# A change to a kernel

A Trainium2 kernel in raw Bass. Each change is traced through the code before it is run; then its result is given, and at the end why.

## The inputs

From the reference program:

~~~python
kernel_name = 'mk_conv_attn_hybrid_d2_conv_nchw256_r2_6672eb'
~~~

The reference program's inputs, by name, type and shape:

~~~text
x: float32 [8, 128, 32, 32]
L0_conv_Wq: float32 [64, 128]
L0_conv_bq: float32 [64]
L0_conv_Wk: float32 [64, 128]
L0_conv_bk: float32 [64]
L0_conv_Wv: float32 [64, 128]
L0_conv_bv: float32 [64]
L0_conv_Wo: float32 [128, 64]
L0_conv_bo: float32 [128]
L1_attn_W_in: float32 [584, 128]
L1_attn_conv_w: float32 [320, 4]
L1_attn_conv_b: float32 [320]
L1_attn_dt_bias: float32 [8]
L1_attn_A_log: float32 [8]
L1_attn_Dp: float32 [8]
L1_attn_gnorm_w: float32 [256]
L1_attn_norm_w: float32 [128]
L1_attn_W_out: float32 [128, 256]
L1_ffn_router_w: float32 [8, 128]
L1_ffn_w1: float32 [8, 128, 128]
L1_ffn_b1: float32 [8, 128]
L1_ffn_w2: float32 [8, 128, 128]
L1_ffn_b2: float32 [8, 128]
~~~

## The kernel

This version passes the check below. Parts that the changes do not touch are left out, as marked.

~~~python
from contextlib import ExitStack
import concourse.bass as bass
from concourse import mybir
ALU = mybir.AluOpType
ACT = mybir.ActivationFunctionType
F32 = mybir.dt.float32
F32R = mybir.dt.float32r
AX_X = mybir.AxisListType.X
AX_XY = mybir.AxisListType.XY
P = 128
# ... lines 11 to 17 stand in the diff
    DV = wv.shape[1]
    NT = N // P
    GN_EPS = 1e-5
    R = N // DV
    QSCALE = DK ** -0.5
    DI = wout.shape[1] * P
    NH = dt_bias.shape[1]
    HD = DI // NH
    DS = 32
    DCONV = conv_w.shape[2]
    LN_EPS = 1e-5
    DVE_FRONT_STEPS = 17
    F32_EPS = 2.0 ** -23
    GN2_EPS = 1e-5
    NE = w1.shape[1]
    EXPERT_STEPS = 15
    with ExitStack() as ctx:
        def sb(name, shape, dt=F32):
            return ctx.enter_context(nc.sbuf_tensor(name, shape, dt))
        def sem(name):
            return ctx.enter_context(nc.semaphore(name))
        ps = ctx.enter_context(nc.psum_tensor("ps", [P, 8, BANK], F32))
        w_qk = sb("w_qk", [P, 2 * DK])
        b_qk = sb("b_qk", [P, 1])
        w_v = sb("w_v", [P, DV])
        b_v = sb("b_v", [P, DV])
        w_o = sb("w_o", [P, P])
        b_o = sb("b_o", [P, 1])
        id_f = sb("id_f", [P, P])
        neg_half = sb("neg_half", [P, 2 * NT])
        neg_one = sb("neg_one", [P, NT])
        X = sb("X", [P, B, N])
        gst = sb("gst", [P, B, 2, 6])
        gmv = sb("gmv", [P, B, 2])
        gE = sb("gE", [P, B, 2])
        gm = sb("gm", [P, B, 2])
        gvar = sb("gvar", [P, B])
        grs = sb("grs", [P, B])
        w_zh = sb("w_zh", [P, DI + NH], F32R)
        w_zl = sb("w_zl", [P, DI + NH], F32R)
        w_xh = sb("w_xh", [P, 3, P], F32R)
        w_xl = sb("w_xl", [P, 3, P], F32R)
        n_w = sb("n_w", [P, 1])
        cw = sb("cw", [P, 3, DCONV])
        cb = sb("cb", [P, 3])
        dtb = sb("dtb", [P, NH])
        a_neg = sb("a_neg", [P, NH])
        dsk = sb("dsk", [P, NH])
        w_out = sb("w_out", [P, 2, P])
# ... lines 67 to 76 stand in the diff
            return A.enter_context(nc.sbuf_tensor(name, shape, dt))
        def msb(name, shape, dt=F32):
            return M.enter_context(nc.sbuf_tensor(name, shape, dt))
        q_a, q_b, k_a, v_st = [asb("q_a0", [P, N], F32R)], [asb("q_b0", [P, N], F32R)], [asb("k_a0", [P, N], F32R)], \
            [asb("v_st0", [P, NT, 2 * DV], F32R)]
        xn = asb("xn", [P, N])
        v_f = asb("v_f", [P, NT, DV])
        q_a.append(asb("q_a1", [P, N], F32R))
        q_b.append(asb("q_b1", [P, N], F32R))
        k_a.append(asb("k_a1", [P, N], F32R))
        v_st.append(asb("v_st1", [P, NT, 2 * DV], F32R))
        probs = asb("probs", [P, 2, N])
        pt_h = asb("pt_h", [P, NT, N], F32R)
        pt_l = asb("pt_l", [P, NT, N], F32R)
        nmax = asb("nmax", [P, NT])
        rsum = [asb(f"rsum{u}", [P, NT]) for u in range(2)]
        rinv = asb("rinv", [P, NT])
        o_t = asb("o_t", [P, N])
# ... lines 95 to 102 stand in the diff
        xc = msb("xc", [P, N])
        xt = msb("xt", [P, NT, P])
        xh = msb("xh", [P, N], F32R)
        xl = msb("xl", [P, N], F32R)
        bst = msb("bst", [P, NT, 6])
        bmv = msb("bmv", [P, NT, 2])
        bve = msb("bve", [P, 2, NT])
        nmean = msb("nmean", [P, NT])
        rs = msb("rs", [P, 2, NT])
        rp1 = msb("rp1", [P, NT])
        rnb = msb("rnb", [P, 2, NT])
        res = [msb("res0", [P, NT, P])]
        cacc = msb("cacc", [P, 3, N])
        xst = msb("xst", [P, 2, N])
        b_t = msb("b_t", [DS, N])
        dtr = msb("dtr", [P, NT, NH])
# ... lines 119 to 127 left out
        zs = [msb(f"zs{u}", [P, 2, N]) for u in range(2)]
        c_t = [msb(f"c_t{u}", [DS, N]) for u in range(2)]
        b_tok = [msb(f"b_tok{u}", [P, NT, DS]) for u in range(2)]
        g_sb = [msb(f"g_sb{u}", [P, NT, P]) for u in range(2)]
# ... lines 132 to 137 left out
        dcy = [msb(f"dcy{u}", [P, NH, P]) for u in range(2)]
        mix = dcy
# ... lines 140 to 146 left out
        sqt = msb("sqt", [P, 2, N])
        sve = msb("sve", [P, NT])
        srs = msb("srs", [P, NT])
        y_t = msb("y_t", [P, 2, N])
        M.close()
        E = ExitStack()
        def esb(name, shape, dt=F32):
            return E.enter_context(nc.sbuf_tensor(name, shape, dt))
# ... lines 155 to 159 left out
        b2_f = esb("b2_f", [NT * NE, N])
# ... lines 161 to 170 left out
        acc, uh, ul = [esb("acc0", [P, NT, P])], [esb("uh0", [P, N], F32R)], [esb("ul0", [P, N], F32R)]
# ... lines 172 to 186 left out
        uh.append(esb("uh1", [P, N], F32R))
        ul.append(esb("ul1", [P, N], F32R))
        hid = [esb(f"hid{u}", [P, BANK]) for u in range(2)]
        o_ch = [esb(f"o_ch{u}", [P, N]) for u in range(2)]
# ... lines 191 to 193 left out
        consts_set = sem("consts_set")
# ... lines 195 to 274 left out
        m_inner_ready = sem("m_inner_ready")
        m_rows_read = sem("m_rows_read")
        m_skip_ready = sem("m_skip_ready")
        m_decay_product = sem("m_decay_product")
        m_decay_ready = sem("m_decay_ready")
        m_mix_ready = sem("m_mix_ready")
# ... lines 281 to 295 left out
        m_carried_skip_ready = sem("m_carried_skip_ready")
        m_gated_ready = sem("m_gated_ready")
        m_squares_summed = sem("m_squares_summed")
        m_dt_copied = sem("m_dt_copied")
        a_exp_ready = sem("a_exp_ready")
        m_softplus_step = sem("m_softplus_step")
        m_factors_ready = sem("m_factors_ready")
        m_wend_ready = sem("m_wend_ready")
        attention_done = sem("attention_done")
        stat_groups = [(0, 1), (1, 2), (2, B)]
        S = [ps[:, 0:2, :], ps[:, 2:4, :]]
        T = ps[:, 4:6, :]
        O = ps[:, 6:8, :]
        lo_banks, hi_banks = ps[:, 0:2, :], ps[:, 2:4, :]
        cum_dram = nc.dram_tensor("cum_dram", (2, 2, NT * NH, P), F32, kind="Internal").ap()
        block = ctx.enter_context(nc.Block())
# ... lines 312 to 318 stand in the diff
            with engine.Fori(0, B // 2 - 1) as i:
                for odd in range(2):
                    body(2 * i + (1 + odd), 1 - odd, False, False)
            body(B - 1, 1, False, True)
        def by_picture(b, banks):
            return O if isinstance(b, int) and b == 0 else banks
        def attended(engine, body):
            body(0, 0, True, False)
            with engine.Fori(0, B // 2 - 1) as i:
                for odd in range(2):
                    body(2 * i + (1 + odd), 1 - odd, False, False)
            body(B - 1, 1, False, True)
        @block.sync
        def _(sp):
            for b in range(B):
                sp.dma_start(X[:, b, :], x[b]).then_inc(picture_loaded, 16)
# ... lines 335 to 340 left out
            sp.dma_start(cst_f[:, 0, :], sel_rows).then_inc(mamba_weights_loaded, 16)
            sp.dma_start(cst_f[:, 1, :], head_rows).then_inc(mamba_weights_loaded, 16)
            def decay_rows(b, u, first, last):
# ... lines 344 to 351 left out
                for part in range(2):
# ... lines 353 to 355 left out
                    r0 = 2 * NT + NH * part
                    sp.dma_start(lhs_c[u][r0:r0 + NH].bitcast(F32), rows).then_inc(m_rows_read, 16)
                sp.wait_ge(m_rows_read, 64 * (b + 1))
                sp.sem_inc(wait_carrier, 1)
            scanned(sp, decay_rows)
            sp.wait_ge(m_inner_ready, B)
            sp.wait_ge(m_x_updated, B - 1)
            sp.sem_inc(out_free, 2)
            for dst, src in expert_loads:
                sp.dma_start(dst[:], src).then_inc(e_weights_loaded, 16)
            with sp.Fori(0, B // 2) as i:
                for u in range(2):
                    b = 2 * i + u
                    sp.wait_ge(e_out_ready, b + 1)
                    sp.dma_start(out[b], o_ch[u][:]).then_inc(out_stored, 16)
                    sp.wait_ge(out_stored, 16 * (b + 1))
                    sp.sem_inc(out_free, 1)
        @block.gpsimd
        def _(pool):
            nc.gpsimd.memset(neg_one[:], -1.0)
            nc.gpsimd.memset(neg_half[:], -0.5).then_inc(consts_set, 1)
            pool.wait_ge(consts_set, 1)
            for n, (b0, b1) in enumerate(stat_groups):
                pool.wait_ge(var_ready, n + 1)
                nc.gpsimd.tensor_tensor(grs[:, b0:b1], gvar[:, b0:b1], neg_half[:, b0:b1],
                                        ALU.pow).then_inc(rstd_ready, 1)
            def heads(t):
                return t.rearrange("p (h d) -> p h d", h=NH)
            def per_head(t):
                return t.rearrange("p (h o) -> p h o", o=1).to_broadcast([t.shape[0], NH, HD])
            def norms(b, u):
                pool.wait_ge(m_var_ready, b + 1)
                nc.gpsimd.tensor_tensor(rs[:], bve[:], neg_half[:, 0:2 * NT].rearrange("p (n t) -> p n t", n=2),
                                        ALU.pow).then_inc(m_rstd_ready, 1)
                pool.wait_ge(m_rstd_ready, b + 1)
                nc.gpsimd.tensor_tensor(rp1[:], rs[:, 0, :], ones_f[:, 0:NT], ALU.add)
                nc.gpsimd.tensor_tensor(rnb[:], rs[:], nmean[:].rearrange("p (o t) -> p o t", o=1).to_broadcast([P, 2, NT]),
                                        ALU.mult).then_inc(m_scales_ready, 1)
            def operands(b, u, c, first):
# ... lines 395 to 397 left out
                nc.gpsimd.tensor_tensor(heads(xw[c % 2][:]), heads(xs[u][:, c, :]), per_head(wend[u][:, c, :]),
                                        ALU.mult).then_inc(m_xw_ready, 1)
                nc.gpsimd.tensor_tensor(heads(xdt[c % 2][:]), heads(xs[u][:, c, :]), per_head(dts[u][:, c, :]),
                                        ALU.mult).then_inc(m_xdt_ready, 1)
                nc.gpsimd.tensor_tensor(heads(xsk[c % 2][:]), heads(xs[u][:, c, :]), per_head(dsk[:, :]),
                                        ALU.mult).then_inc(m_skip_ready, 1)
            def with_skip(b, c):
                pool.wait_ge(m_skip_ready, NT * b + c + 1)
                pool.wait_ge(m_carried_ready, (NT - 1) * b + c)
                nc.gpsimd.tensor_tensor(yo2[c % 2][:], yof[c % 2][:], xsk[c % 2][:],
                                        ALU.add).then_inc(m_carried_skip_ready, 1)
# ... lines 409 to 417 left out
            def scan(b, u, first, last):
                for c in range(NT):
# ... lines 420 to 423 left out
                    if c < NT - 2:
                        pool.wait_ge(m_state_ready, (NT - 1) * b + c + 1)
                        nc.gpsimd.tensor_tensor(heads(sdec[:]), heads(state[(c + 1) % 2][:]),
                                                per_head(eo[u][0:DS, 2, NH * (c + 1):NH * (c + 2)]),
                                                ALU.mult).then_inc(m_state_decayed, 1)
# ... lines 429 to 439 left out
            def norm(b, u):
# ... lines 441 to 443 left out
                nc.gpsimd.tensor_tensor(enb[:], ers[:], emv[:, :, 0], ALU.mult).then_inc(e_shift_ready, 1)
                pool.wait_ge(e_shift_ready, 2 * b + 1)
                nc.gpsimd.tensor_tensor(enb[:], enb[:], neg_one[:], ALU.mult).then_inc(e_shift_ready, 1)
# ... lines 447 to 462 left out
        def _(pe):
            def group_means(n):
                b0, b1 = stat_groups[n]
                pe.wait_ge(moments_ready, n + 1)
                nc.tensor.matmul(ps[:, 7, 2 * b0:2 * b1], gmean[:], gE[:, b0:b1, :].rearrange("p b s -> p (b s)"),
                                 start=True, stop=True).then_inc(groups_ready, 1)
            def scores(b, u, j, start=False):
                if not (start and j < 2):
                    pe.wait_ge(probs_ready, NT * b + j - 1)
                for h in range(2):
                    o = S[j % 2][:, h, :]
                    kk = k_a[u][:, h * BANK:(h + 1) * BANK]
# ... lines 475 to 477 left out
            def projections(b):
# ... lines 479 to 481 left out
                for h in range(2):
                    last = nc.tensor.matmul(O[:, h, :], w_qk[:], xn[:, h * BANK:(h + 1) * BANK], start=True, stop=True)
# ... lines 484 to 490 left out
            def turn(b, j, start):
                pe.wait_ge(probs_ready, NT * b + j + 1)
                for h in range(2):
                    if not (start and j == 0):
                        pe.wait_ge(probs_low_ready, 2 * (NT * b + j - 1) + h + 1)
                    for k in range(4):
                        last = nc.tensor.transpose(T[:, h, k * P:(k + 1) * P],
                                                   probs[:, j % 2, (4 * h + k) * P:(4 * h + k + 1) * P], id_f[:])
                    last.then_inc(probs_turned, 1)
            def pv(b, u, h, quarter):
# ... lines 501 to 504 left out
                for k in range(2 * quarter, 2 * quarter + 2):
                    for part in (pt_h, pt_l):
                        last = nc.tensor.matmul(O[:, h, :], v_st[u][:, k, :], part[:, k, h * BANK:(h + 1) * BANK],
# ... lines 508 to 563 left out
            def cols(banks, t, w):
                q = BANK // w
# ... lines 566 to 570 left out
            def group(b, u, g, h):
# ... lines 572 to 578 left out
                r = slice(h * BANK, (h + 1) * BANK)
                last = split((hi_banks, lo_banks, hi_banks)[g][:, h, :], (w_xh[:, g, :], w_xl[:, g, :]),
# ... lines 581 to 583 left out
            def turn_in(b):
# ... lines 585 to 587 left out
                for t in range(NT):
                    last = nc.tensor.transpose(cols(by_picture(b, lo_banks), t, P), xc[:, t * P:(t + 1) * P], id_f[:])
                last.then_inc(m_tokens_turned, 1)
            def turn_normed(b, u):
# ... lines 592 to 594 left out
                else:
                    pe.wait_ge(m_inner_ready, b)
                if not isinstance(b, int) or b > 1:
                    pe.wait_ge(m_x_updated, b - 1)
                for t in range(NT):
                    last = nc.tensor.transpose(cols(by_picture(b, hi_banks), t, P), xt[:, t, :], id_f[:])
# ... lines 601 to 608 left out
            def gates(b, u, g, h):
# ... lines 610 to 615 left out
                r = slice(h * BANK, (h + 1) * BANK)
                c = slice(g * P, (g + 1) * P)
                last = split((lo_banks, hi_banks)[g][:, h, :], (w_zh[:, c], w_zl[:, c]), (xh[:, r], xl[:, r]))
                if h == 1:
                    last.then_inc(m_z_product, 1)
            def turn_x(b, u, g):
                pe.wait_ge(m_silu_ready, 3 * b + g + 1)
                pe.wait_ge(m_z_ready, 2 * b + g + 1)
                for t in range(NT):
                    last = nc.tensor.transpose(cols((lo_banks, hi_banks)[g], t, P), xst[:, g, t * P:(t + 1) * P], id_f[:])
                last.then_inc(m_x_turned, 1)
            def cumulate(b, u):
                pe.wait_ge(m_dt_ready, b + 1)
                pe.wait_ge(m_conv_ready, 3 * b + 2)
                nc.tensor.matmul(lo_banks[:, 0, 0:64], tri_f[:], dec_a[:], start=True, stop=True)
                nc.tensor.matmul(lo_banks[:, 0, 64:128], ones_f[:], dec_a[:], start=True, stop=True)
                nc.tensor.matmul(lo_banks[0:64, 1, 0:P], dec_a[:], tri_f[:], start=True,
                                 stop=True).then_inc(m_cumulated, 1)
            def turn_b(b, u):
                pe.wait_ge(m_silu_ready, 3 * b + 3)
                pe.wait_ge(m_x_gathered, 3 * b + 1)
                pe.sem_inc(wait_carrier, 1)
                for t in range(NT):
                    last = nc.tensor.transpose(lo_banks[:, 0, t * DS:(t + 1) * DS], b_t[:, t * P:(t + 1) * P],
                                               id_f[0:DS, 0:DS])
                last.then_inc(m_x_turned, 1)
            def inner_products(b, u):
                pe.wait_ge(m_x_gathered, 3 * b + 2)
                for t in range(NT):
                    r = slice(t * P, (t + 1) * P)
                    last = nc.tensor.matmul(cols(hi_banks, t, P), b_t[:, r], c_t[u][:, r], start=True, stop=True)
                last.then_inc(m_inner_product, 1)
            def decay(b, u, c, first=False):
                if c == 0:
                    pe.wait_ge(m_rows_read, 64 * (b + 1))
# ... lines 651 to 661 stand in the diff
                if c == 0:
                    pe.wait_ge(m_x_gathered, 3 * b + 3)
                    if not first:
                        pe.wait_ge(m_carried_ready, (NT - 1) * b)
                else:
                    pe.wait_ge(m_state_ready, (NT - 1) * b + c)
                    if c >= 2:
                        pe.wait_ge(m_carried_ready, (NT - 1) * b + c - 1)
                nc.tensor.matmul(ps[0:DS, 7, 0:DI], b_tok[u][:, c, :], xw[c % 2][:], start=True,
                                 stop=True).then_inc(m_state_product, 1)
            def sum_of_squares(b, c):
                pe.wait_ge(m_square_ready, NT * b + c + 1)
                for g in range(2):
                    last = nc.tensor.matmul(ps[:, 6, DI + c:DI + c + 1], sqt[:, g, c * P:(c + 1) * P], ones_f[:, 0:1],
                                            start=(g == 0), stop=(g == 1))
                if c == NT - 1:
                    last.then_inc(m_squares_summed, 1)
            def out_product(b):
                pe.wait_ge(m_gated_ready, NT * b + NT)
                if not isinstance(b, int) or b < B - 1:
                    pe.wait_ge(m_inner_ready, b + 2)
                for c in range(NT):
                    for g in range(2):
                        last = nc.tensor.matmul(cols(hi_banks, c, P), y_t[:, g, c * P:(c + 1) * P], w_out[:, g, :],
                                                start=(g == 0), stop=(g == 1))
                last.then_inc(m_out_product, 1)
            def scan(b, u, first, last):
                for c in range(NT):
# ... lines 690 to 700 left out
                    if c >= 1:
# ... lines 702 to 704 left out
                        nc.tensor.matmul(ps[:, 7, DI:2 * DI], c_t[u][:, c * P:(c + 1) * P], state[c % 2][:],
                                         start=True, stop=True).then_inc(m_carried_product, 1)
                    if not last:
                        pieces(b + 1, 1 - u, c - 0.25)
                    if c + 1 < NT:
                        decay(b, u, c + 1)
                    if not last:
                        pieces(b + 1, 1 - u, c)
                    if c >= 1 or not first:
                        pe.wait_ge(m_gated_ready, NT * b + c)
                    if c == 0 and not first:
                        pe.wait_ge(m_square_mean_ready, b)
                    if c >= 2:
                        sum_of_squares(b, c - 2)
                    pe.wait_ge(m_mix_ready, NT * b + c + 1)
                    pe.wait_ge(m_xdt_ready, NT * b + c + 1)
                    for g in range(2):
                        for q in range(4):
# ... lines 723 to 738 stand in the diff
                    elif c == 3:
                        pe.wait_ge(m_x_gathered, 3 * B)
                        turn_tokens(0)
                    elif c == 4:
                        pe.wait_ge(e_weights_split, 1)
                        pe.wait_ge(m_x_updated, B - 1)
                        logits(0, 0)
                    elif c == 6:
                        turn_weights(0, 0)
                    elif c == 7:
                        second_biases(0)
            pe_parts = [(turn_normed, (), 1.5), (group, (0, 0), 3), (group, (0, 1), 3), (steps, (), 3),
                        (group, (1, 0), 3.5), (group, (1, 1), 3.5), (group, (2, 0), 4.5),
                        (group, (2, 1), 4.5), (cumulate, (), 5), (gates, (0, 0), 6), (gates, (0, 1), 6),
                        (gates, (1, 0), 6), (gates, (1, 1), 6), (turn_x, (0,), 6), (turn_x, (1,), 6),
                        (turn_b, (), 6.75), (inner_products, (), 7.5)]
            def pieces(b, u, slot):
                for part, of, at in pe_parts:
                    if at == slot:
                        part(b, u, *of)
            Y_BANKS = [(3, 6, 7)[n % 3] for n in range(2 * NE - 1)] + [6]
            def expert(b, u, n):
# ... lines 761 to 764 left out
                r = slice(h * BANK, (h + 1) * BANK)
                split(ps[:, 4 + n % 2, :], (w1_h[:, e, :], w1_l[:, e, :]),
                      (uh[u][:, r], ul[u][:, r])).then_inc(e_hidden_product, 1)
            def second(b, n, first):
# ... lines 769 to 775 left out
                for t in range(4):
                    last = nc.tensor.matmul(ps[:, Y_BANKS[n], t * P:(t + 1) * P], hid[n % 2][:, t * P:(t + 1) * P],
                                            w2_f[:, e, :], start=True, stop=True)
                last.then_inc(e_second_product, 1)
            def turn_tokens(b):
# ... lines 781 to 785 left out
                for t in range(NT):
                    last = nc.tensor.transpose(cols(lo_banks, t, P), un[:, t, :], id_f[:])
                last.then_inc(e_turned, 1)
            def logits(b, u):
# ... lines 790 to 792 left out
                for t in range(NT):
                    r = slice(t * P, (t + 1) * P)
                    last = split(ps[:, 2, t * NE:(t + 1) * NE], (uh[u][:, r], ul[u][:, r]), (rw_h[:], rw_l[:]))
                last.then_inc(e_logits, 1)
            def turn_weights(b, u):
                pe.wait_ge(e_gates_ready, b + 1)
                pe.sem_inc(wait_carrier, 1)
                nc.tensor.transpose(ps[0:NT * NE, 2, P:2 * P], comb[u][:].rearrange("p t e -> p (t e)"),
                                    id_f[:]).then_inc(e_gates_turned, 1)
            def second_biases(b):
                pe.wait_ge(e_gates_copied, b + 1)
                for h in range(2):
                    last = nc.tensor.matmul(lo_banks[:, h, :], comb_t[:], b2_f[:, h * BANK:(h + 1) * BANK],
                                            start=True, stop=True)
                last.then_inc(e_bias_product, 1)
            def turn_out(b, u):
# ... lines 809 to 811 left out
                for t in range(NT):
                    done = nc.tensor.transpose(cols(lo_banks, t, P), acc[u][:, t, :], id_f[:])
                done.then_inc(e_sum_turned, 1)
# ... lines 815 to 863 left out
        def _(act):
# ... lines 865 to 935 left out
            def high(b, u):
                act.wait_ge(m_normed_turned, b + 1)
                nc.scalar.activation(two(xh[:]), by_picture(b, hi_banks), ACT.Copy).then_inc(m_xh_ready, 1)
            def tap(b, u, g):
                banks = (hi_banks, lo_banks, hi_banks)[g]
# ... lines 941 to 947 left out
            def silus(b, u):
                for g in range(2):
                    act.wait_ge(m_z_product, 3 * b + 2 + g)
                    nc.scalar.activation(two(zs[u][:, g, :]), (lo_banks, hi_banks)[g], ACT.Silu).then_inc(m_z_ready, 1)
# ... lines 952 to 963 left out
            def gather_x(b, u):
                for g in range(2):
                    act.wait_ge(m_x_turned, 3 * b + g + 1)
                    nc.scalar.activation(xs[u][:, :, g * P:(g + 1) * P].rearrange("p (a t) c -> p a t c", a=2),
                                         (lo_banks, hi_banks)[g].rearrange("p a (t c) -> p a t c", c=P),
# ... lines 969 to 980 left out
            def decays(b, c, first):
# ... lines 982 to 984 left out
                nc.scalar.activation(dcy[c % 2][:].rearrange("p (a h) t -> p a (h t)", a=2), ps[:, 4:6, :],
                                     ACT.Exp).then_inc(m_decay_ready, 1)
            def scan(b, u, first, last):
                for c in range(NT):
                    if c == 0:
                        if not last:
                            pieces(b + 1, 1 - u, c)
# ... lines 992 to 994 left out
                    if not last:
                        pieces(b + 1, 1 - u, c - 0.25)
# ... lines 997 to 1000 left out
                    if c >= 1 and not last:
                        pieces(b + 1, 1 - u, c)
                    if c >= 1:
                        square(b, c - 1)
                    if not last:
                        pieces(b + 1, 1 - u, c + 0.5)
# ... lines 1007 to 1016 left out
            def pieces(b, u, slot):
                for part, of, at in act_parts:
                    if at == slot:
                        part(b, u, *of)
# ... lines 1021 to 1035 left out
            def gelu(b, n):
# ... lines 1037 to 1039 left out
                nc.scalar.activation(hid[n % 2][:], ps[:, 4 + n % 2, :], ACT.Gelu,
# ... lines 1041 to 1078 left out
        def _(dve):
            def statistics(b):
                dve.wait_ge(picture_loaded, 16 * (b + 1))
                for h in range(2):
                    last = nc.vector.bn_stats(gst[:, b, h, :], X[:, b, h * BANK:(h + 1) * BANK])
# ... lines 1084 to 1091 left out
            def moments(n):
                b = slice(*stat_groups[n])
                nc.vector.tensor_copy(gE[:, b, 0], gmv[:, b, 0])
                link(nc.vector.tensor_tensor(gE[:, b, 1], gmv[:, b, 0], gmv[:, b, 0], ALU.mult))
                nc.vector.tensor_tensor(gE[:, b, 1], gE[:, b, 1], gmv[:, b, 1], ALU.add).then_inc(moments_ready, 1)
            def variances(n):
                b = slice(*stat_groups[n])
                dve.wait_ge(groups_ready, n + 1)
                means = ps[:, 7, 2 * b.start:2 * b.stop].rearrange("p (b s) -> p b s", s=2)
                link(nc.vector.tensor_copy(gm[:, b, :], means))
                link(nc.vector.tensor_tensor(gvar[:, b], gm[:, b, 0], gm[:, b, 0], ALU.mult))
                link(nc.vector.tensor_tensor(gvar[:, b], gm[:, b, 1], gvar[:, b], ALU.subtract))
                nc.vector.tensor_scalar(gvar[:, b], gvar[:, b], 0.0, GN_EPS, ALU.max, ALU.add).then_inc(var_ready, 1)
            def prepare_mamba():
                dve.wait_ge(mamba_weights_loaded, 16 * (len(loads) - 9 + 2))
                link(nc.vector.tensor_scalar(w_z[:], w_z[:], n_w[:, 0:1], None, ALU.mult))
                link(nc.vector.tensor_scalar(w_x[:], w_x[:], n_w[:, 0:1], None, ALU.mult))
                for g in range(2):
# ... lines 1110 to 1117 stand in the diff
                link(done)
                nc.vector.tensor_tensor(w_zl[:], w_z[:], w_zh[:].bitcast(F32), ALU.subtract)
                link(nc.vector.tensor_tensor(w_xl[:], w_x[:], w_xh[:].bitcast(F32), ALU.subtract))
                dve.wait_ge(a_exp_ready, 1)
                link(nc.vector.tensor_scalar(a_neg[:], a_neg[:], -1.0, None, ALU.mult))
            def normalize(b, n):
                dve.wait_ge(rstd_ready, n + 1)
                nc.vector.tensor_scalar(xn[:], X[:, b, :], gm[:, b, 0:1], grs[:, bass.ds(b, 1)],
                                        ALU.subtract, ALU.mult).then_inc(xn_ready, 1)
            def q_and_k(b, u):
                dve.wait_ge(qk_high_ready, 3 * b + 3)
                tq = O[0:DK].rearrange("p a (c r) -> p (a c) r", r=R)
                qh = q_a[u][0:DK].bitcast(F32).rearrange("p (r c) -> p c r", r=R)
                for dst, r0 in ((q_b[u], 0), (q_a[u], DK)):
                    nc.vector.scalar_tensor_tensor(dst[r0:r0 + DK].rearrange("p (r c) -> p c r", r=R), tq,
                                                   b_qk[0:DK, 0:1], qh, ALU.add, ALU.subtract).then_inc(qk_low_ready, 1)
                nc.vector.scalar_tensor_tensor(k_a[u][DK:2 * DK].rearrange("p (a n) -> p a n", a=2), O[DK:2 * DK],
                                               b_qk[DK:2 * DK, 0:1],
                                               k_a[u][0:DK].bitcast(F32).rearrange("p (a n) -> p a n", a=2),
                                               ALU.add, ALU.subtract).then_inc(qk_low_ready, 1)
            def v_parts(b, u):
                dve.wait_ge(v_product, b + 1)
                v_bias = b_v[:].rearrange("p (o v) -> p o v", o=1).to_broadcast([P, NT, DV])
# ... lines 1141 to 1155 left out
            def divide(b, u):
# ... lines 1157 to 1160 left out
                nc.vector.tensor_tensor(o_n[:], O[:, 0, :].rearrange("p (k v) -> p k v", v=DV),
                                        rinv[:].rearrange("p (k o) -> p k o", o=1).to_broadcast([P, NT, DV]),
                                        ALU.mult).then_inc(o_normed, 1)
# ... lines 1164 to 1218 left out
            def per_head(t, d=HD):
                return t.rearrange("p (h o) -> p h o", o=1).to_broadcast([t.shape[0], NH, d])
            def tile(t, banks=lo_banks):
                return banks[:, t // 4, (t % 4) * P:(t % 4 + 1) * P]
            def front(b, u):
# ... lines 1224 to 1230 left out
                def statistics():
# ... lines 1232 to 1239 left out
                    nc.vector.tensor_scalar(nmean[:], bmv[:, :, 0], -1.0, None, ALU.mult)
                    step(nc.vector.tensor_scalar(bve[:, 0, :], bmv[:, :, 1], LN_EPS, None, ALU.add))
                    nc.vector.scalar_tensor_tensor(bve[:, 1, :], bve[:, 0, :], F32_EPS, bmv[:, :, 1],
                                                   ALU.mult, ALU.add).then_inc(m_var_ready, 1)
                def low():
                    dve.wait_ge(m_xh_ready, b + 1)
                    nc.vector.tensor_tensor(two(xl[:]), by_picture(b, hi_banks), two(xh[:].bitcast(F32)),
                                            ALU.subtract).then_inc(m_xl_ready, 1)
                def conv(g, k):
                    rows = P if g < 2 else 2 * DS
                    banks = (hi_banks, lo_banks, hi_banks)[g][0:rows].rearrange("p a n -> p (a n)")
                    if k == 1:
                        dve.wait_ge(m_tap_ready, 3 * b + g + 1)
                    ins = nc.vector.scalar_tensor_tensor(cacc[0:rows, g, k:N], banks[:, 0:N - k],
                                                         cw[0:rows, g, DCONV - 1 - k:DCONV - k],
                                                         cacc[0:rows, g, k:N], ALU.mult, ALU.add)
# ... lines 1256 to 1259 left out
                def steps():
                    dve.wait_ge(m_dt_copied, b + 1)
                    step(nc.vector.tensor_tensor(dtr[:], dtr[:],
                                                 dtb[:].rearrange("p (o h) -> p o h", o=1).to_broadcast([P, NT, NH]),
                                                 ALU.add))
                    nc.vector.scalar_tensor_tensor(dta[:], xf, -1.0, xf, ALU.mult,
                                                   ALU.max).then_inc(m_exponent_ready, 1)
                def softplus(half):
# ... lines 1268 to 1273 left out
                    else:
                        step(nc.vector.tensor_tensor(dtc[:], dtc[:], dti[:], ALU.mult))
                        step(nc.vector.tensor_tensor(dtl[:], dtl[:], dtc[:], ALU.add))
                        step(nc.vector.scalar_tensor_tensor(df, xf, 0.0, dtl[:], ALU.max, ALU.add))
                        nc.vector.tensor_tensor(dec_a[:].rearrange("p (c h) -> p c h", h=NH), dts[u][:],
                                                a_neg[:].rearrange("p (o h) -> p o h", o=1).to_broadcast([P, NT, NH]),
                                                ALU.mult).then_inc(m_dt_ready, 1)
                def exponents():
                    dve.wait_ge(m_cumulated, b + 1)
                    nc.vector.tensor_copy(ein[:, 2, :], ps[:, 0, 64:128])
                    if not isinstance(b, int) or b > 0:
                        dve.wait_ge(m_rows_read, 64 * b)
                    nc.vector.tensor_copy(ein[:, 0, :], ps[:, 0, 0:64])
                    step(nc.vector.tensor_copy(cth[:], ps[0:64, 1, 0:P]))
                    nc.vector.tensor_tensor(ctl[:], ps[0:64, 1, 0:P], cth[:].bitcast(F32),
                                            ALU.subtract).then_inc(m_rows_ready, 1)
                    nc.vector.tensor_tensor(ein[:, 1, :], ps[:, 0, 64:128], ein[:, 0, :],
                                            ALU.subtract).then_inc(m_exponent_ready, 1)
                def ends():
                    dve.wait_ge(m_factors_ready, b + 1)
                    nc.vector.tensor_tensor(wend[u][:].rearrange("p c h -> p (c h)"), eo[u][:, 1, :], df,
                                            ALU.mult).then_inc(m_wend_ready, 1)
# ... lines 1296 to 1303 stand in the diff
                        (conv, (1, 3), 4), (softplus, (0,), 4.5), (softplus, (1,), 4.5),
                        (exponents, (), 4.5), (conv, (2, 1), 5), (conv, (2, 2), 5), (conv, (2, 3), 5),
# ... lines 1306 to 1314 stand in the diff
                                        ALU.add).then_inc(m_square_mean_ready, 1)
            def output(b, u):
                dve.wait_ge(m_rms_ready, b + 1)
                dve.wait_ge(m_out_product, b + 1)
                for c in range(NT):
                    last = nc.vector.scalar_tensor_tensor(X[:, b, c * P:(c + 1) * P], tile(c, hi_banks),
                                                          srs[:, c:c + 1], res[u][:, c, :], ALU.mult, ALU.add)
                last.then_inc(m_x_updated, 1)
            def run_at(parts, slot):
                for part, of, at in parts:
                    if at == slot:
                        part(*of)
            def scan(b, u, first, last):
                if not last:
                    parts = front(b + 1, 1 - u)
                else:
# ... lines 1331 to 1334 left out
                for c in range(NT):
# ... lines 1336 to 1339 left out
                    if c < NT - 1:
# ... lines 1341 to 1343 left out
                        if c == 0:
                            nc.vector.tensor_copy(state[1][:], ps[0:DS, 7, 0:DI]).then_inc(m_state_ready, 1)
                        else:
                            dve.wait_ge(m_state_decayed, (NT - 2) * b + c)
                            nc.vector.tensor_tensor(state[(c + 1) % 2][:], ps[0:DS, 7, 0:DI], sdec[:],
                                                    ALU.add).then_inc(m_state_ready, 1)
                    if c >= 1:
                        dve.wait_ge(m_carried_product, (NT - 1) * b + c)
                        if c >= 3 or not first:
                            dve.wait_ge(m_carried_skip_ready, (NT - 1) * b + c - 2)
                        nc.vector.tensor_tensor(heads(yof[c % 2][:]), heads(ps[:, 7, DI:2 * DI]),
                                                per_head(eo[u][:, 0, NH * c:NH * c + NH]), ALU.mult).then_inc(m_carried_ready, 1)
# ... lines 1356 to 1366 left out
                    nc.vector.tensor_tensor(y_t[:, :, r], ps[:, 6, 0:DI].rearrange("p (g t) -> p g t", g=2),
                                            zs[u][:, :, r], ALU.mult).then_inc(m_gated_ready, 1)
# ... lines 1369 to 1379 left out
            def by_tile(t, n):
                return t.rearrange("p (t o) -> p t o", o=1).to_broadcast([P, NT, n])
            def scores(b, u):
                n = [0]
                io = iota[:].rearrange("p (o e) -> p o e", o=1).to_broadcast([P, NT, NE])
# ... lines 1385 to 1401 left out
                def largest():
                    dve.wait_ge(e_logits, b + 1)
                    step(nc.vector.tensor_copy(lg[:].rearrange("p t e -> p (t e)"), ps[:, 2, 0:NT * NE]))
# ... lines 1405 to 1408 left out
                    nc.vector.tensor_tensor(tsh[:], top[:], top[:, :, 0:1].to_broadcast([P, NT, 8]),
                                            ALU.subtract).then_inc(e_top_ready, 1)
                def places():
# ... lines 1412 to 1415 left out
                    nc.vector.tensor_tensor(oh1[:], io, tif[:, :, 0:1].to_broadcast([P, NT, NE]), ALU.is_equal)
                    step(nc.vector.tensor_tensor(oh2[:], io, tif[:, :, 1:2].to_broadcast([P, NT, NE]), ALU.is_equal))
                def softmax():
# ... lines 1419 to 1421 left out
                    step(nc.vector.tensor_tensor(tp[:], tex[:, :, 0:2], by_tile(trc[:], 2), ALU.mult))
# ... lines 1423 to 1425 left out
                def weights():
                    step(nc.vector.tensor_tensor(tp[:], tp[:], by_tile(tw[:], 2), ALU.mult))
                    nc.vector.tensor_tensor(oh1[:], oh1[:], tp[:, :, 0:1].to_broadcast([P, NT, NE]), ALU.mult)
                    step(nc.vector.tensor_tensor(oh2[:], oh2[:], tp[:, :, 1:2].to_broadcast([P, NT, NE]), ALU.mult))
                    nc.vector.tensor_tensor(comb[u][:], oh1[:], oh2[:], ALU.add).then_inc(e_gates_ready, 1)
                def turned():
                    dve.wait_ge(e_gates_turned, b + 1)
                    nc.vector.tensor_copy(comb_t[:], ps[0:NT * NE, 2, P:2 * P]).then_inc(e_gates_copied, 1)
# ... lines 1434 to 1440 left out
            def experts(b, u, first, last):
# ... lines 1442 to 1444 left out
                for k in range(2 * NE):
# ... lines 1446 to 1450 left out
                    for t in range(4):
                        tt = 4 * h + t
                        done = nc.vector.scalar_tensor_tensor(acc[u][:, tt, :], ps[:, bank, t * P:(t + 1) * P],
                                                              comb[u][:, tt, e:e + 1], acc[u][:, tt, :],
                                                              ALU.mult, ALU.add)
                    done.then_inc(e_added, 1)
# ... lines 1457 to 1460 left out
            nc.vector.tensor_scalar(w_qk[:, 0:DK], w_qk[:, 0:DK], QSCALE, None, ALU.mult)
            link(nc.vector.tensor_scalar(b_qk[0:DK, :], b_qk[0:DK, :], QSCALE, None, ALU.mult))
            link(statistics(0))
            moments(0)
            variances(0)
            normalize(0, 0)
            q_and_k(0, 0)
            v_parts(0, 0)
            maximum(0, 0)
            maximum(0, 1)
            attended(dve, attend)
            divide(B - 1, 1)
            residual(B - 1)
            dve.sem_inc(attention_done, 1)
            for part, of, _ in first_parts[2:]:
                part(*of)
            scanned(dve, scan)
            mean_square(B - 1)
            output(B - 1, 1)
# ... lines 1480 to 1486 stand in the diff
    import concourse.bacc as bacc
    from concourse.bass_utils import run_bass_kernel_spmd as run
    g = {k: np.asarray(v) for k, v in inputs.items()}
    a = {
        "x": g["x"].reshape(8, 128, 1024),
        "wqk": np.concatenate([g["L0_conv_Wq"].T, g["L0_conv_Wk"].T], 1),
        "bqk": np.concatenate([g["L0_conv_bq"], g["L0_conv_bk"]])[:, None],
        "wv": g["L0_conv_Wv"].T,
        "bv_rows": np.broadcast_to(g["L0_conv_bv"], (128, 64)),
        "wo2": np.concatenate([g["L0_conv_Wo"].T] * 2, 0),
        "bo": g["L0_conv_bo"][:, None],
        "ident": np.eye(128, dtype=np.float32),
        "fold": np.tile(np.eye(64, dtype=np.float32), (2, 1)),
        "group_mean": np.kron(np.eye(32), np.full((4, 4), 0.25)).astype(np.float32),
    }
    w_in, cwt, cbs = g["L1_attn_W_in"], g["L1_attn_conv_w"], g["L1_attn_conv_b"]
    xbc = w_in[256:576]
    order = np.concatenate([np.arange(256), np.tile(np.arange(256, 320), 2)])
    rows = np.arange(32)
# ... lines 1506 to 1511 stand in the diff
    b2_blocks = b2_blocks.reshape(64, 1024)
    a |= {
        "wz": np.concatenate([w_in[:256], w_in[576:]]).T,
        "wx": xbc[order].T.reshape(128, 3, 128),
        "norm_w": g["L1_attn_norm_w"][:, None],
        "conv_w": cwt[order].reshape(3, 128, 4).transpose(1, 0, 2),
        "conv_b": cbs[order].reshape(3, 128).T,
        "dt_bias": np.broadcast_to(g["L1_attn_dt_bias"], (128, 8)),
        "a_log": np.broadcast_to(g["L1_attn_A_log"], (128, 8)),
        "d_skip": np.broadcast_to(g["L1_attn_Dp"], (128, 8)),
        "wout": g["L1_attn_W_out"].T.reshape(2, 128, 128).transpose(1, 0, 2),
# ... lines 1523 to 1531 stand in the diff
        "w2": g["L1_ffn_w2"].transpose(1, 0, 2),
        "b2_blocks": b2_blocks,
        "iota8": np.broadcast_to(np.arange(8, dtype=np.float32), (128, 8)),
    }
    nc = bacc.Bacc("TRN2", target_bir_lowering=False, num_devices=1)
    arrays, args = {}, []
    for name in _INS:
        v = np.ascontiguousarray(a[name])
        arrays[f"in_{name}"] = v
        args.append(nc.dram_tensor(f"in_{name}", v.shape, mybir.dt.from_np(v.dtype), kind="ExternalInput").ap())
    out = nc.dram_tensor("out_0", (8, 128, 1024), F32, kind="ExternalOutput").ap()
    hybrid_kernel(nc, *args, out)
    r = run(nc, [arrays], core_ids=[0])
    return r.results[0]["out_0"].reshape(8, 128, 32, 32)
~~~

## The check

Each version is built for the chip and then run in the instruction-level simulator with its race detector on. The run must end, and the outputs must be finite and agree with the reference within bounds. A version can fail by a data race, a semaphore race, a deadlock, NaN or inf, wrong values, a read of memory that it has not written, or a refusal by the build. The simulator fills memory that was never written with NaN and refuses most reads of bytes that still belong to an earlier tile.

## Change 1, to the kernel above

~~~diff
--- before.py
+++ after.py
@@ -11,7 +11,7 @@
 BANK = 512
 def hybrid_kernel(nc, x, wqk, bqk, wv, bv_rows, wo2, bo, ident, fold, group_mean,
                   wz, wx, norm_w, conv_w, conv_b, dt_bias, a_log, d_skip, wout, gnorm_w,
-                  tri, ones, neg_mask, sel_rows, head_rows,
+                  tri, ones, sel_rows, head_rows,
                   router, w1, b1, w2, b2_blocks, iota8, out):
     B, C, N = x.shape
     DK = bqk.shape[0] // 2
@@ -67,10 +67,8 @@
         g_w = sb("g_w", [P, 2])
         tri_f = sb("tri_f", [P, P])
         ones_f = sb("ones_f", [P, P])
-        mask_r = sb("mask_r", [P, BANK], F32R)
-        id_r = sb("id_r", [P, P], F32R)
-        lhs_c = [sb(f"lhs_c{u}", [32, NT, P], F32R) for u in range(2)]
-        rhs_c = [sb(f"rhs_c{u}", [32, NH, P], F32R) for u in range(2)]
+        lhs_c = [sb(f"lhs_c{u}", [P, NT, P], F32R) for u in range(2)]
+        rhs_c = [sb(f"rhs_c{u}", [P, NH, P], F32R) for u in range(2)]
         A = ExitStack()
         M = ExitStack()
         def asb(name, shape, dt=F32):
@@ -95,8 +93,7 @@
         o_n = asb("o_n", [P, NT, DV])
         w_z = asb("w_z", [P, DI + NH])
         w_x = asb("w_x", [P, 3, P])
-        mask_f = asb("mask_f", [P, BANK])
-        cst_f = asb("cst_f", [32, 2, N])
+        cst_f = asb("cst_f", [P, 2, N])
         fold_f = asb("fold_f", [P, DV])
         gmean = asb("gmean", [P, P])
         A.close()
@@ -312,7 +309,7 @@
         loads = [(w_qk, wqk), (b_qk, bqk), (w_v, wv), (b_v, bv_rows), (w_o, wo2), (b_o, bo),
                  (id_f, ident), (fold_f, fold), (gmean, group_mean), (w_z, wz), (w_x, wx), (n_w, norm_w),
                  (cw, conv_w), (cb, conv_b), (dtb, dt_bias), (a_neg, a_log), (dsk, d_skip), (w_out, wout),
-                 (g_w, gnorm_w), (tri_f, tri), (ones_f, ones), (mask_f, neg_mask)]
+                 (g_w, gnorm_w), (tri_f, tri), (ones_f, ones)]
         expert_loads = [(w1_f, w1), (w2_f, w2), (b1_f, b1), (b2_f, b2_blocks), (rw_f, router), (iota, iota8)]
         def scanned(engine, body):
             body(0, 0, True, False)
@@ -651,11 +648,9 @@
                 if not (first and c == 0):
                     pe.wait_ge(m_decay_ready, NT * b + c)
                 for h in range(2):
-                    o = ps[:, 4 + h, :]
-                    nc.tensor.matmul(o, id_r[:], mask_r[:], start=True, stop=False)
-                    done = nc.tensor.matmul(o, lhs_c[u][:, c, :],
+                    done = nc.tensor.matmul(ps[:, 4 + h, :], lhs_c[u][:, c, :],
                                             rhs_c[u][:, 4 * h:4 * h + 4, :].rearrange("p h t -> p (h t)"),
-                                            start=False, stop=True)
+                                            start=True, stop=True)
                 done.then_inc(m_decay_product, 1)
             def state_product(b, u, c, first):
                 pe.wait_ge(m_xw_ready, NT * b + c + 1)
@@ -723,16 +718,16 @@
                             h = 4 * g + q
                             nc.tensor.matmul(ps[q * HD:(q + 1) * HD, 6, g * P:(g + 1) * P],
                                              xdt[c % 2][:, h * HD:(h + 1) * HD], mix[c % 2][:, h, :],
-                                             start=True, stop=False, tile_position=(0, q * HD))
-                        if g == 0 and not last:
-                            pieces(b + 1, 1 - u, c + 0.25)
-                        if c == 0:
-                            pe.wait_ge(m_skip_ready, NT * b + 1)
-                        else:
-                            pe.wait_ge(m_carried_skip_ready, (NT - 1) * b + c)
+                                             start=(g == 0), stop=False, tile_position=(0, q * HD),
+                                             skip_group_check=True)
+                    if c == 0:
+                        pe.wait_ge(m_skip_ready, NT * b + 1)
+                    else:
+                        pe.wait_ge(m_carried_skip_ready, (NT - 1) * b + c)
+                    for g in range(2):
                         done = nc.tensor.matmul(ps[:, 6, g * P:(g + 1) * P],
                                                 (xsk[0] if c == 0 else yo2[c % 2])[:, g * P:(g + 1) * P], id_f[:],
-                                                start=False, stop=True)
+                                                start=False, stop=True, skip_group_check=True)
                     done.then_inc(m_y_product, 1)
                     if not last:
                         pieces(b + 1, 1 - u, c + 0.5)
@@ -1110,8 +1105,6 @@
                     nc.vector.tensor_scalar(w_out[:, g, :], w_out[:, g, :], g_w[:, g:g + 1], None, ALU.mult)
                 nc.vector.tensor_copy(w_zh[:], w_z[:])
                 nc.vector.tensor_copy(w_xh[:], w_x[:])
-                nc.vector.tensor_copy(mask_r[:], mask_f[:])
-                nc.vector.tensor_copy(id_r[:], id_f[:])
                 for u in range(2):
                     nc.vector.tensor_copy(lhs_c[u][:].rearrange("p c t -> p (c t)"), cst_f[:, 0, :])
                     done = nc.vector.tensor_copy(rhs_c[u][:].rearrange("p c t -> p (c t)"), cst_f[:, 1, :])
@@ -1296,8 +1289,9 @@
                 def inner():
                     assert n[0] == DVE_FRONT_STEPS, n
                     dve.wait_ge(m_inner_product, b + 1)
-                    nc.vector.tensor_copy(g_sb[u][:].rearrange("p (a t) s -> p a (t s)", a=2),
-                                          hi_banks).then_inc(m_inner_ready, 1)
+                    nc.vector.tensor_tensor(g_sb[u][:], hi_banks.rearrange("p a (t s) -> p (a t) s", s=P),
+                                            tri_f[:].rearrange("p (o s) -> p o s", o=1).to_broadcast([P, NT, P]),
+                                            ALU.mult).then_inc(m_inner_ready, 1)
                     dve.wait_ge(m_inner_ready, b + 1)
                 return [(statistics, (), -0.25), (low, (), 2), (conv, (0, 1), 3.5), (conv, (0, 2), 3.5),
                         (conv, (0, 3), 3.5), (steps, (), 3.5), (conv, (1, 1), 4), (conv, (1, 2), 4),
@@ -1306,9 +1300,9 @@
                         (ends, (), 7), (inner, (), 7.5)]
             def mixed(b, u, c):
                 dve.wait_ge(m_decay_ready, NT * b + c + 1)
-                nc.vector.tensor_tensor(mix[c % 2][:], dcy[c % 2][:],
-                                        g_sb[u][:, c:c + 1,
-                                                :].to_broadcast([P, NH, P]), ALU.mult).then_inc(m_mix_ready, 1)
+                nc.vector.scalar_tensor_tensor(mix[c % 2][:], dcy[c % 2][:], 1.0,
+                                               g_sb[u][:, c:c + 1, :].to_broadcast([P, NH, P]),
+                                               ALU.min, ALU.mult).then_inc(m_mix_ready, 1)
             def mean_square(b):
                 dve.wait_ge(m_squares_summed, b + 1)
                 nc.vector.tensor_scalar(sve[:], ps[:, 6, DI:DI + NT], 1.0 / DI, GN2_EPS, ALU.mult,
@@ -1480,7 +1474,7 @@
             scanned(dve, experts)
 _INS = ['x', 'wqk', 'bqk', 'wv', 'bv_rows', 'wo2', 'bo', 'ident', 'fold', 'group_mean',
         'wz', 'wx', 'norm_w', 'conv_w', 'conv_b', 'dt_bias', 'a_log', 'd_skip', 'wout', 'gnorm_w',
-        'tri', 'ones', 'neg_mask', 'sel_rows', 'head_rows',
+        'tri', 'ones', 'sel_rows', 'head_rows',
         'router', 'w1', 'b1', 'w2', 'b2_blocks', 'iota8']
 def kernel(**inputs):
     import numpy as np
@@ -1506,6 +1500,9 @@
     sel = (rows[:, None, None] % 8 == np.arange(8)[None, :, None]) & (rows[:, None, None] < 16)
     head = -1.0 * ((rows[:, None, None] % 8 == np.arange(8)[None, :, None]) & (rows[:, None, None] >= 16))
     full = np.ones((32, 8, 128), np.float32)
+    pair = np.arange(64)[:, None]
+    pair_of = np.tile(np.arange(128) // 2, 8)[None, :]
+    none = np.zeros((32, 1024), np.float32)
     b2_blocks = np.zeros((8, 8, 8, 128), np.float32)
     for t in range(8):
         b2_blocks[t, :, t] = g["L1_ffn_b2"]
@@ -1523,9 +1520,10 @@
         "gnorm_w": g["L1_attn_gnorm_w"].reshape(2, 128).T,
         "tri": np.triu(np.ones((128, 128), np.float32)),
         "ones": np.ones((128, 128), np.float32),
-        "neg_mask": np.tile(np.tril(np.full((128, 128), -1e30, np.float32), -1), (1, 4)),
-        "sel_rows": (sel * full).astype(np.float32).reshape(32, 1024),
-        "head_rows": (head * full).astype(np.float32).reshape(32, 1024),
+        "sel_rows": np.concatenate([(sel * full).astype(np.float32).reshape(32, 1024), none,
+                                    (pair_of == pair).astype(np.float32)]),
+        "head_rows": np.concatenate([(head * full).astype(np.float32).reshape(32, 1024), none,
+                                     np.where(pair_of < pair, np.float32(-1e30), np.float32(0.0))]),
         "router": g["L1_ffn_router_w"].T,
         "w1": g["L1_ffn_w1"].transpose(1, 0, 2),
         "b1": g["L1_ffn_b1"].T,
~~~

### Trace

1. Hunks in diff order.
 - Signature and `_INS`: `neg_mask` dropped.
 - Allocations: `mask_r`, `id_r` and `mask_f` removed; `lhs_c`, `rhs_c` and `cst_f` go from 32 to 128 partitions.
 - `loads`: one entry fewer, which feeds the count on `mamba_weights_loaded`.
 - `decay`: one matmul per bank 4/5 with K=128 and `start=True, stop=True`.
 - Y product, bank 6: the g=1 head products lose `start`, the identity products move behind all eight, `pieces(..., c + 0.25)` goes, `skip_group_check` is added.
 - `prepare_mamba`: two copies removed.
 - `inner`: PSUM banks 2,3 times `tri_f` into `g_sb[u]`.
 - `mixed`: min with 1.0, then times `g_sb`.
 - Host: `sel_rows` and `head_rows` become 128 rows.

2. Shapes on the host. `sel` and `head` give [32,1024], `none` gives [32,1024], and `pair_of == pair` broadcasts [1,1024] against [64,1] to [64,1024]. The total is 128 rows, matching `cst_f[:, 0, :]` of [128, N] with N=1024. `np.where(..., np.float32(-1e30), np.float32(0.0))` stays float32. `_INS` and the parameter list drop the same name in the same place, so the positional order agrees.

3. Space and placement. A tensor of fewer partitions already reserves its bytes on all 128, so `lhs_c`, `rhs_c` and `cst_f` do not grow. The removed tensors free 2048 + 512 bytes outside A and 2048 inside. Does the shift make an early M write land on live attention data? The M tensors allocated first (`xc`, `xt`, `xh`, `xl`, then the small ones and `res0`) lie over the first A tensors, none of which moves relative to the common base. Only `cst_f`, `fold_f` and `gmean` move, by 2048 bytes, at roughly 119 to 130 KB into A. `cst_f` is last read by `prepare_mamba`, on the DVE. Its place in the omitted lines is not shown, but the 2048-byte shift stays within the late part of A. No new early writer appears there.

4. Load count. The DVE waits for `16 * (len(loads) - 9 + 2)`. Before, 22 entries give 15 loads and 240; now 21 entries give 14 loads and 224. The load loop is left out; the expression tracks the list, and both `cst_f` DMAs count as the `+ 2`. A full count means all 14 have landed. That also covers `tri_f`, which `inner` now reads on the same engine.

5. Contents of the constant rows. `lhs_c[u]` receives `cst_f[:, 0, :]` and `rhs_c[u]` receives `cst_f[:, 1, :]` over all 128 partitions, with F32R output from a DVE copy. The data rows of `lhs_c` are written at `r0 = 2 * NT + NH * part`, which is 16 and 24, so rows 16 to 31. Rows 32 to 63 are zero in both, and rows 64 to 127 are constants that the printed DMA does not touch. The `rhs_c` row DMAs are left out and unchanged. Every row of the K=128 contraction is therefore written. PE order: `m_rows_read >= 64*(b+1)` follows DMAs that follow `m_rows_ready`, a DVE increment issued behind the linked copies.

6. Is the mask right? For output partition s and column t, rows 64+j contribute `(s//2 == j)` times -1e30 where `t//2 < j`. That is -1e30 exactly when t//2 < s//2.
 - s=0: nothing is masked, and all t are valid.
 - s=64, t=63: 31 < 32, masked. t=64: kept.
 - s=127: t=125 is masked (62 < 63), t=126 is not, although 126 < 127.
 So for odd s, the entry t=s-1 escapes. All kept entries get products of exactly zero, so the cumulative difference keeps its precision.

7. What happens to the escaped entry? Its exponent is cum[t]-cum[s] with s one later. `a_neg` is negative, so the exponent is positive: one step's decay, and exp can exceed 1. `mixed` applies `ALU.min` with 1.0 first and then multiplies by `g_sb`, so even a large exponential becomes 1. `g_sb` must then be zero there. `inner_products` uses `b_t[:, r]` as stationary and `c_t` as moving, so partitions are s and columns are t. `tri` is `np.triu`, which is 1 for s <= t, so [127,126] is 0. The product is 0. Valid entries have an exponent at or below zero up to rounding, so the clamp alters only rounding at 1. The values agree.

8. Legality of `inner`. `hi_banks` is [P,2,512], and "p a (t s) -> p (a t) s" merges because 512 = 4*128. It has one PSUM input and one SBUF input; the Trainium skill's PSUM page allows at most one PSUM tensor input for a VectorE instruction. The output is fp32 SBUF [P,8,128], and the broadcast has the same shape. It still follows `m_inner_product` and increments `m_inner_ready` once. It calls no `step`, so the 17 of `DVE_FRONT_STEPS` holds. `mixed` uses the two-op form with a float scalar already seen in `bve` (`F32_EPS`), writes in place with identical patterns, and all operands are in SBUF starting at partition 0.

9. `decay`. Banks 4 and 5 are each written by one matmul of 512 columns with `start=True`. The removed matmul carried no wait or increment. `done` is the h=1 matmul, and `m_decay_product` still rises once per c. The `m_decay_ready` wait protecting ACT's read of banks 4,5 stays.

10. Y product bits, bank 6, c=0. In g=0, q=0..3 each writes quadrant q (HD=32) with `start=True`. By the Trainium skill's PSUM page this clears the bits of the whole bank in that quadrant, then sets columns 0..127. In g=1, q=0..3 writes columns 128..255 with `start=False`. Could a bit be set there? The g=0 matmul of the same quadrant cleared it and nothing lies between, so it overwrites. The two identity products cover all partitions with bits set on both column ranges and add. The old form with `start=True` at g=1 would now clear g=0's bits before its identity product; `start=(g == 0)` avoids that.

11. Middle and last trips. At c=5, `sum_of_squares(b, 3)` writes column 259 with `start=True` and clears all quadrants' bits, but it is issued before the g=0 products and ends its group. The g=0 starts then clear again. Between the head and identity products only waits remain. At c=7 the same holds. Square sums at 256+c lose only bits, and their finished data stays. The group check is skipped on the ten Y matmuls, while the others open and close their own groups.

12. Did removing `pieces(b + 1, 1 - u, c + 0.25)` drop work? The `pe_parts` slots are 1.5, 3, 3.5, 4.5, 5, 6, 6.75 and 7.5. None equals c + 0.25; 6.75 is served by the call at c - 0.25 with c=7. Nothing is lost.

13. Waits around Y. `m_gated_ready >= NT*b+c` still precedes the first write of bank 6, so the DVE read of the previous tile is done before all ten matmuls. `m_skip_ready` or `m_carried_skip_ready` precedes both identity products. Can the later wait block? Pool's `with_skip` depends on `m_carried_ready`, whose DVE producer needs `m_carried_product`, issued earlier in the same trip. No cycle forms. `done` is the g=1 identity product, and matmuls complete in program order, so `m_y_product` covers both halves.

14. Leftover names. No printed line uses `mask_r`, `id_r`, `mask_f` or `neg_mask` after the change. `link(done)` still binds the last `rhs_c` copy.

15. Weighing. No printed line yields a fault. The riskiest new access is the g=1 head product with `start=False` in bank 6, closed by `start=(g == 0)` clearing the same bank and quadrant immediately before. Second is the half-masked pair, closed by `ALU.min` and the `tri_f` product. Remaining doubt lies in the handling of the skipped group check and in omitted lines. The forecast is a pass.

Verdict before the run: it passes the check (chance of passing: 90 in 100).

### Result

The version passed the check. It also gave the right result on a Trainium2 chip.

## Why change 1 passed

A near version produced NaN or inf:

~~~text
NonfiniteError: dt.float32@ps_set+2048:[[4096, 128], [1, 1024]]_acted has 3052 nonfinite elements, 2.3284912109375%
~~~

From that version to this one:

~~~diff
--- before.py
+++ after.py
@@ -94,5 +94,5 @@
         w_z = asb("w_z", [P, DI + NH])
         w_x = asb("w_x", [P, 3, P])
-        cst_f = asb("cst_f", [32, 2, N])
+        cst_f = asb("cst_f", [P, 2, N])
         fold_f = asb("fold_f", [P, DV])
         gmean = asb("gmean", [P, P])
@@ -370,7 +370,4 @@
         @block.gpsimd
         def _(pool):
-            for u in range(2):
-                nc.gpsimd.memset(lhs_c[u][:].bitcast(F32), 0.0)
-                nc.gpsimd.memset(rhs_c[u][:].bitcast(F32), 0.0)
             nc.gpsimd.memset(neg_one[:], -1.0)
             nc.gpsimd.memset(neg_half[:], -0.5).then_inc(consts_set, 1)
@@ -1109,8 +1106,7 @@
                 nc.vector.tensor_copy(w_zh[:], w_z[:])
                 nc.vector.tensor_copy(w_xh[:], w_x[:])
-                dve.wait_ge(consts_set, 1)
                 for u in range(2):
-                    nc.vector.tensor_copy(lhs_c[u][0:32].rearrange("p c t -> p (c t)"), cst_f[:, 0, :])
-                    done = nc.vector.tensor_copy(rhs_c[u][0:32].rearrange("p c t -> p (c t)"), cst_f[:, 1, :])
+                    nc.vector.tensor_copy(lhs_c[u][:].rearrange("p c t -> p (c t)"), cst_f[:, 0, :])
+                    done = nc.vector.tensor_copy(rhs_c[u][:].rearrange("p c t -> p (c t)"), cst_f[:, 1, :])
                 link(done)
                 nc.vector.tensor_tensor(w_zl[:], w_z[:], w_zh[:].bitcast(F32), ALU.subtract)
@@ -1505,4 +1501,7 @@
     head = -1.0 * ((rows[:, None, None] % 8 == np.arange(8)[None, :, None]) & (rows[:, None, None] >= 16))
     full = np.ones((32, 8, 128), np.float32)
+    pair = np.arange(64)[:, None]
+    pair_of = np.tile(np.arange(128) // 2, 8)[None, :]
+    none = np.zeros((32, 1024), np.float32)
     b2_blocks = np.zeros((8, 8, 8, 128), np.float32)
     for t in range(8):
@@ -1522,6 +1521,8 @@
         "tri": np.triu(np.ones((128, 128), np.float32)),
         "ones": np.ones((128, 128), np.float32),
-        "sel_rows": (sel * full).astype(np.float32).reshape(32, 1024),
-        "head_rows": (head * full).astype(np.float32).reshape(32, 1024),
+        "sel_rows": np.concatenate([(sel * full).astype(np.float32).reshape(32, 1024), none,
+                                    (pair_of == pair).astype(np.float32)]),
+        "head_rows": np.concatenate([(head * full).astype(np.float32).reshape(32, 1024), none,
+                                     np.where(pair_of < pair, np.float32(-1e30), np.float32(0.0))]),
         "router": g["L1_ffn_router_w"].T,
         "w1": g["L1_ffn_w1"].transpose(1, 0, 2),
~~~

The risk is overflow in `decays`, where `ACT.Exp` reads `ps[:, 4:6, :]` before anything can clamp or zero it. Below the diagonal (t < s) the exponent is positive and grows with s-t.

The passing version adds the mask inside the one matmul. Rows 64 to 127 pair `(pair_of == pair)` with `np.where(pair_of < pair, np.float32(-1e30), np.float32(0.0))`, so every entry with t//2 < s//2 gets -1e30. Only t = s-1 for odd s escapes, with one step's positive exponent. That stayed finite in this run. `ALU.min` with 1.0 and the `tri_f` factor in `g_sb` then reduce it to 0.

The near version shares those two later lines but set both operands to 0.0 by `memset` and filled only `[0:32]`. Its extra rows added nothing, so the lower triangle was unmasked. The message names the ACT view of `ps` at element 2048 = 4*512, 1024 wide: banks 4 and 5. It counts 3052 nonfinite of 131072 elements.

The deciding rule comes from the message: a nonfinite ACT value stops the run, even though min with 1.0 and a zero factor follow. The bank 6 change holds separately: `start=(g == 0)` clears each quadrant's bits once, and both column ranges then accumulate, as the Trainium skill's PSUM page states. The chip run also gave the right result.

The trace in hindsight. The forecast was right. Step 6 decided it: it worked out which entries the pair rows mask and found that only t = s-1 for odd s escapes. Steps 7 and 15 are incomplete. "so even a large exponential becomes 1" is true of the arithmetic, but the check stops at the `ACT.Exp` output, before `mixed`. "closed by `ALU.min` and the `tri_f` product" omits that the near version had both and failed. The -1e30 rows bound all but one step's exponent. That step's size was never bounded from the code; the run settles it for these inputs. The pass also settles the group-check doubt. Steps 3 to 5 leaned on left-out lines for early writers, the load loop and the `rhs_c` rows.

To carry over. When a mask is moved from before an exponential to a clamp or zero factor after it, bound the exponent of every entry left unmasked, because the check here rejects a nonfinite value at the activation itself.
